# Reordering of the drain steps in the attention and mixture-of-experts pipeline: output transpose, gate exponential and gate-step interleave

A Trainium2 kernel in raw Bass, reviewed for correctness before it was run.

## The reference

~~~python
import numpy as np
import jax
import jax.numpy as jnp
def _softmax(x, axis=-1):
    return jax.nn.softmax(x, axis=axis)
def _gelu(x):
    return jax.nn.gelu(x, approximate=True)
def _silu(x):
    return jax.nn.silu(x)
def _sigmoid(x):
    return jax.nn.sigmoid(x)
def _layernorm(x, axis=-1, eps=1e-5):
    m = jnp.mean(x, axis=axis, keepdims=True)
    v = jnp.var(x, axis=axis, keepdims=True)
    return (x - m) / jnp.sqrt(v + eps)
def _scatter_add(tgt, idx, src, axis=0):
    return tgt.at[idx].add(src)
def _segment_sum(src, seg, n):
    return jax.ops.segment_sum(src, seg, n)
kernel_name = 'mk_conv_attn_hybrid_d2_conv_nchw128_3eaeef'
def setup_inputs(seed: int = 0):
    np.random.seed(seed)
    _w = jnp.asarray
    def _rec_inputs():
        import jax
        import jax.numpy as jnp
        _gk = jax.random.key(seed)
        x = -0.000929 + 1 * jax.random.normal(jax.random.fold_in(_gk, 1), (2, 128, 64, 64), jnp.float32)
        return x
    x = _rec_inputs()
    def _L0_conv_setup():
        import jax, jax.numpy as jnp
        import numpy as np
        B, DIM, H, W = (2, 128, 64, 64)
        DH, HEADS, K = (32, 4, 7)
        def _ln(x, g, b):
            mu = jnp.mean(x, -1, keepdims=True)
            var = jnp.mean((x - mu) ** 2, -1, keepdims=True)
            return (x - mu) * jax.lax.rsqrt(var + 1e-05) * g + b
        def _na2d(x, qkv_w, qkv_b, rpb, proj_w, proj_b):
            Bb, Hh, Ww, C = x.shape
            k = K
            qkv = (x @ qkv_w.T + qkv_b).reshape(Bb, Hh, Ww, 3, HEADS, DH).transpose(3, 0, 4, 1, 2, 5)
            q = qkv[0] * DH ** (-0.5)
            kt, vt = (qkv[1], qkv[2])
            def starts(n):
                return jnp.clip(jnp.arange(n) - k // 2, 0, n - k)
            nh = starts(Hh)[:, None] + jnp.arange(k)
            nw = starts(Ww)[:, None] + jnp.arange(k)
            ih = nh[:, None, :, None]
            iw = nw[None, :, None, :]
            Kw = kt[:, :, ih, iw, :]
            Vw = vt[:, :, ih, iw, :]
            attn = jnp.einsum('bnhwd,bnhwijd->bnhwij', q, Kw)
            bih = (nh - jnp.arange(Hh)[:, None] + (k - 1))[:, None, :, None]
            biw = (nw - jnp.arange(Ww)[:, None] + (k - 1))[None, :, None, :]
            attn = attn + rpb[:, bih, biw][None]
            attn = jax.nn.softmax(attn.reshape(Bb, HEADS, Hh, Ww, k * k), -1).reshape(Bb, HEADS, Hh, Ww, k, k)
            out = jnp.einsum('bnhwij,bnhwijd->bnhwd', attn, Vw)
            out = out.transpose(0, 2, 3, 1, 4).reshape(Bb, Hh, Ww, C)
            return out @ proj_w.T + proj_b
        key = jax.random.key(seed)
        ks = jax.random.split(key, 8)
        d = DIM
        w = lambda k_, sh: jax.random.normal(k_, sh, jnp.float32) * 0.02
        inp = {'x': jax.random.normal(ks[0], (B, DIM, H, W), jnp.float32)}
        inp.update(g1=jnp.ones(d), be1=jnp.zeros(d), g2=jnp.ones(d), be2=jnp.zeros(d), g3=jnp.ones(d), be3=jnp.zeros(d), g4=jnp.ones(d), be4=jnp.zeros(d))
        inp['qkv_w'] = w(ks[1], (3 * d, d))
        inp['qkv_b'] = jnp.zeros(3 * d)
        inp['rpb'] = w(ks[2], (HEADS, 2 * K - 1, 2 * K - 1))
        inp['proj_w'] = w(ks[3], (d, d))
        inp['proj_b'] = jnp.zeros(d)
        inp['w1'] = w(ks[4], (d, d))
        inp['bl1'] = jnp.zeros(d)
        inp['w2'] = w(ks[5], (d, d))
        inp['bl2'] = jnp.zeros(d)
        inp['w3'] = w(ks[6], (d, d))
        inp['bl3'] = jnp.zeros(d)
        return inp
    _L0_conv_all = _L0_conv_setup()
    _L0_conv_in = {k: v for k, v in _L0_conv_all.items() if k in ('g1', 'be1', 'g2', 'be2', 'g3', 'be3', 'g4', 'be4', 'qkv_w', 'qkv_b', 'rpb', 'proj_w', 'proj_b', 'w1', 'bl1', 'w2', 'bl2', 'w3', 'bl3', )}
    del _L0_conv_all
    def _L1_attn_setup():
        import jax, jax.numpy as jnp
        import numpy as np
        B, T, D = (4, 2048, 128)
        key = jax.random.key(seed)
        k1, k2, k3 = jax.random.split(key, 3)
        x = jax.random.normal(k1, (B, T, D), dtype=jnp.float32)
        lim = 1.0 / np.sqrt(D)
        W = jax.random.uniform(k2, (3 * D, D), dtype=jnp.float32, minval=-lim, maxval=lim)
        b = jax.random.uniform(k3, (3 * D,), dtype=jnp.float32, minval=-lim, maxval=lim)
        return {'x': x, 'W': W, 'b': b}
    _L1_attn_all = _L1_attn_setup()
    _L1_attn_in = {k: v for k, v in _L1_attn_all.items() if k in ('W', 'b', )}
    del _L1_attn_all
    def _L1_ffn_setup():
        import jax, jax.numpy as jnp
        import numpy as np
        B, N, D, C, E, K = (8, 8192, 128, 128, 8, 2)
        key = jax.random.key(seed)
        k0, k1, k2 = jax.random.split(key, 3)
        x = jax.random.normal(k0, (B, N, D), dtype=jnp.float32)
        router_w = jax.random.normal(k1, (D, E), dtype=jnp.float32) * 0.05
        router_b = jnp.zeros((E,), dtype=jnp.float32)
        expert_w = jax.random.normal(k2, (E, D, C), dtype=jnp.float32) * (1.0 / np.sqrt(D))
        expert_b = jnp.zeros((E, C), dtype=jnp.float32)
        return {'x': x, 'router_w': router_w, 'router_b': router_b, 'expert_w': expert_w, 'expert_b': expert_b}
    _L1_ffn_all = _L1_ffn_setup()
    _L1_ffn_in = {k: v for k, v in _L1_ffn_all.items() if k in ('router_w', 'router_b', 'expert_w', 'expert_b', )}
    del _L1_ffn_all
    return {
        "x": x,
        "L0_conv_g1": _L0_conv_in["g1"],
        "L0_conv_be1": _L0_conv_in["be1"],
        "L0_conv_g2": _L0_conv_in["g2"],
        "L0_conv_be2": _L0_conv_in["be2"],
        "L0_conv_g3": _L0_conv_in["g3"],
        "L0_conv_be3": _L0_conv_in["be3"],
        "L0_conv_g4": _L0_conv_in["g4"],
        "L0_conv_be4": _L0_conv_in["be4"],
        "L0_conv_qkv_w": _L0_conv_in["qkv_w"],
        "L0_conv_qkv_b": _L0_conv_in["qkv_b"],
        "L0_conv_rpb": _L0_conv_in["rpb"],
        "L0_conv_proj_w": _L0_conv_in["proj_w"],
        "L0_conv_proj_b": _L0_conv_in["proj_b"],
        "L0_conv_w1": _L0_conv_in["w1"],
        "L0_conv_bl1": _L0_conv_in["bl1"],
        "L0_conv_w2": _L0_conv_in["w2"],
        "L0_conv_bl2": _L0_conv_in["bl2"],
        "L0_conv_w3": _L0_conv_in["w3"],
        "L0_conv_bl3": _L0_conv_in["bl3"],
        "L1_attn_W": _L1_attn_in["W"],
        "L1_attn_b": _L1_attn_in["b"],
        "L1_ffn_router_w": _L1_ffn_in["router_w"],
        "L1_ffn_router_b": _L1_ffn_in["router_b"],
        "L1_ffn_expert_w": _L1_ffn_in["expert_w"],
        "L1_ffn_expert_b": _L1_ffn_in["expert_b"],
    }
def reference(x, L0_conv_g1, L0_conv_be1, L0_conv_g2, L0_conv_be2, L0_conv_g3, L0_conv_be3, L0_conv_g4, L0_conv_be4, L0_conv_qkv_w, L0_conv_qkv_b, L0_conv_rpb, L0_conv_proj_w, L0_conv_proj_b, L0_conv_w1, L0_conv_bl1, L0_conv_w2, L0_conv_bl2, L0_conv_w3, L0_conv_bl3, L1_attn_W, L1_attn_b, L1_ffn_router_w, L1_ffn_router_b, L1_ffn_expert_w, L1_ffn_expert_b):
    import jax
    import jax.numpy as jnp
    def _L0_conv_ref(x, g1, be1, g2, be2, g3, be3, g4, be4, qkv_w, qkv_b, rpb, proj_w, proj_b, w1, bl1, w2, bl2, w3, bl3):
        import jax, jax.numpy as jnp
        import numpy as np
        B, DIM, H, W = (2, 128, 64, 64)
        DH, HEADS, K = (32, 4, 7)
        def _ln(x, g, b):
            mu = jnp.mean(x, -1, keepdims=True)
            var = jnp.mean((x - mu) ** 2, -1, keepdims=True)
            return (x - mu) * jax.lax.rsqrt(var + 1e-05) * g + b
        def _na2d(x, qkv_w, qkv_b, rpb, proj_w, proj_b):
            Bb, Hh, Ww, C = x.shape
            k = K
            qkv = (x @ qkv_w.T + qkv_b).reshape(Bb, Hh, Ww, 3, HEADS, DH).transpose(3, 0, 4, 1, 2, 5)
            q = qkv[0] * DH ** (-0.5)
            kt, vt = (qkv[1], qkv[2])
            def starts(n):
                return jnp.clip(jnp.arange(n) - k // 2, 0, n - k)
            nh = starts(Hh)[:, None] + jnp.arange(k)
            nw = starts(Ww)[:, None] + jnp.arange(k)
            ih = nh[:, None, :, None]
            iw = nw[None, :, None, :]
            Kw = kt[:, :, ih, iw, :]
            Vw = vt[:, :, ih, iw, :]
            attn = jnp.einsum('bnhwd,bnhwijd->bnhwij', q, Kw)
            bih = (nh - jnp.arange(Hh)[:, None] + (k - 1))[:, None, :, None]
            biw = (nw - jnp.arange(Ww)[:, None] + (k - 1))[None, :, None, :]
            attn = attn + rpb[:, bih, biw][None]
            attn = jax.nn.softmax(attn.reshape(Bb, HEADS, Hh, Ww, k * k), -1).reshape(Bb, HEADS, Hh, Ww, k, k)
            out = jnp.einsum('bnhwij,bnhwijd->bnhwd', attn, Vw)
            out = out.transpose(0, 2, 3, 1, 4).reshape(Bb, Hh, Ww, C)
            return out @ proj_w.T + proj_b
        x = x.transpose(0, 2, 3, 1)
        r = x
        y = _ln(x, g1, be1)
        y = _na2d(y, qkv_w, qkv_b, rpb, proj_w, proj_b)
        y = _ln(y, g2, be2)
        y = y @ w1.T + bl1
        x = y + r
        r = x
        y = _ln(x, g3, be3)
        y = y @ w2.T + bl2
        y = jax.nn.relu(y)
        y = _ln(y, g4, be4)
        y = y @ w3.T + bl3
        x = y + r
        return x.transpose(0, 3, 1, 2)
    def _L1_attn_ref(x, W, b):
        import jax, jax.numpy as jnp
        import numpy as np
        B, T, D = (4, 2048, 128)
        Bx, Tx, Dx = x.shape
        qkv = (x @ W.T + b).reshape(Bx, Tx, 3, Dx)
        q, k, v = (qkv[:, :, 0], qkv[:, :, 1], qkv[:, :, 2])
        q = jax.nn.elu(q) + 1.0
        k = jax.nn.elu(k) + 1.0
        kv = jnp.einsum('bti,btj->btij', k, v)
        kv_cum = jnp.cumsum(kv, axis=1)
        k_cum = jnp.cumsum(k, axis=1)
        num = jnp.einsum('bti,btij->btj', q, kv_cum)
        den = jnp.einsum('bti,bti->bt', q, k_cum)[..., None] + 1e-06
        return num / den
    def _L1_ffn_ref(x, router_w, router_b, expert_w, expert_b):
        import jax, jax.numpy as jnp
        import numpy as np
        B, N, D, C, E, K = (8, 8192, 128, 128, 8, 2)
        router_probs = jax.nn.softmax(x @ router_w + router_b, axis=-1)
        top_p, top_i = jax.lax.top_k(router_probs, K)
        top_p = top_p / jnp.sum(top_p, axis=-1, keepdims=True)
        expert_out = jnp.einsum('bnd,edc->bnec', x, expert_w) + expert_b
        gathered = jnp.take_along_axis(expert_out, top_i[..., None], axis=2)
        return jnp.einsum('bnk,bnkc->bnc', top_p, gathered)
    def _gn(v, G=32, eps=1e-5):
        B_, C_, H_, W_ = v.shape
        g = v.reshape(B_, G, C_ // G, H_, W_)
        m = jnp.mean(g, axis=(2, 3, 4), keepdims=True)
        s = jnp.var(g, axis=(2, 3, 4), keepdims=True)
        return ((g - m) / jnp.sqrt(s + eps)).reshape(v.shape)
    def _ln_c(v, eps=1e-6):
        m = jnp.mean(v, axis=1, keepdims=True)
        s = jnp.var(v, axis=1, keepdims=True)
        return (v - m) / jnp.sqrt(s + eps)
    def _ln_t(v, eps=1e-5):
        m = jnp.mean(v, axis=-1, keepdims=True)
        s = jnp.var(v, axis=-1, keepdims=True)
        return (v - m) / jnp.sqrt(s + eps)
    def _to_tokens(v):
        B_, C_, H_, W_ = v.shape
        return v.reshape(B_, C_, H_ * W_).transpose(0, 2, 1)
    def _from_tokens(t, like):
        B_, C_, H_, W_ = like.shape
        return t.transpose(0, 2, 1).reshape(B_, C_, H_, W_)
    x = x + _L0_conv_ref(_gn(x), L0_conv_g1, L0_conv_be1, L0_conv_g2, L0_conv_be2, L0_conv_g3, L0_conv_be3, L0_conv_g4, L0_conv_be4, L0_conv_qkv_w, L0_conv_qkv_b, L0_conv_rpb, L0_conv_proj_w, L0_conv_proj_b, L0_conv_w1, L0_conv_bl1, L0_conv_w2, L0_conv_bl2, L0_conv_w3, L0_conv_bl3)
    t = _to_tokens(x)
    t = t + _L1_attn_ref(_ln_t(t), L1_attn_W, L1_attn_b)
    t = t + _L1_ffn_ref(_ln_t(t), L1_ffn_router_w, L1_ffn_router_b, L1_ffn_expert_w, L1_ffn_expert_b)
    x = _from_tokens(t, x)
    return x
_drawn_inputs = setup_inputs
def setup_inputs(seed=0):
    import zlib
    import numpy as np
    out = dict(_drawn_inputs(seed))
    spreads = {'L0_conv_g1': (1.0, 0.6),
     'L0_conv_be1': (0.0, 0.339),
     'L0_conv_g2': (1.0, 0.2),
     'L0_conv_be2': (0.0, 0.1),
     'L0_conv_g3': (1.0, 0.2),
     'L0_conv_be3': (0.0, 0.1),
     'L0_conv_g4': (1.0, 0.2),
     'L0_conv_be4': (0.0, 0.1),
     'L0_conv_qkv_b': (0.0, 0.1),
     'L0_conv_proj_b': (0.0, 0.1),
     'L0_conv_bl1': (0.0, 0.1),
     'L0_conv_bl2': (0.0, 0.1),
     'L0_conv_bl3': (0.0, 0.1),
     'L1_ffn_router_b': (0.0, 0.1),
     'L1_ffn_expert_b': (0.0, 0.1)}
    factors = {'L0_conv_rpb': 37.475}
    for name, (base, spread) in spreads.items():
        noise = np.random.default_rng([zlib.crc32(name.encode()), seed]).standard_normal(out[name].shape)
        drawn = base * np.exp(spread * noise) if base else spread * noise
        out[name] = jnp.asarray(drawn.astype(out[name].dtype))
    for name, factor in factors.items():
        out[name] = (out[name] * factor).astype(out[name].dtype)
    return out
~~~

## The kernel before

This version passed the check below.

Parts that the change does not touch are left out, as marked.

~~~python
from contextlib import ExitStack
import numpy as np
import concourse.bass as bass
from concourse import mybir
F32 = mybir.dt.float32
BF16 = mybir.dt.bfloat16
ALU = mybir.AluOpType
ACT = mybir.ActivationFunctionType
AX_X = mybir.AxisListType.X
B, C, H, W = 2, 128, 64, 64
TOK = H * W
HEADS, DH, K = 4, 32, 7
GROUPS = 32
NE = 8
P = 128
R = K // 2
QR, QC = 4, 8
KR, KC = QR + 2 * R, QC + 2 * R
NK = KR * KC
PW = W + 2 * R
PADT = 4
YH = H + 2 * PADT
KH = H + 2 * R
CHR = 8
CHK = CHR * KC
NCH = YH // CHR
STRIPS = W // QC
NSTRIP = B * STRIPS
TILES = H // QR
PAIRS = TILES // 2
NQ = QR * QC
BLK = 512
BROWS = BLK // W
NBLK = B * TOK // BLK
T = BLK // P
FAR = -1.0e30
VEC = ["g1", "be1", "g2", "be2", "g3", "be3", "g4", "be4", "bq", "bk", "bv", "bp", "bl1", "bl3", "lbq", "lbk"]
VI = {n: i for i, n in enumerate(VEC)}
ROWS = ["bp", "bl2", "lbv"]
BIAS = ["p", "z1", "z2", "v"]
# ... lines 41 to 50 left out
def build(nc, x, kept, prep, rows, rpb, laT, expw, rw, rb, expb, out):
    ctx = ExitStack()
    with ctx:
        names = {}
        def sb(stack, name, shape, dt=F32):
            return stack.enter_context(nc.sbuf_tensor(name, shape, dt))
        def ps(stack, name, shape=(P, 512), dt=F32):
            return stack.enter_context(nc.psum_tensor(name, list(shape), dt))
        def sem(name):
            assert name not in names
            names[name] = ctx.enter_context(nc.semaphore(name))
            return names[name]
        passed = {n: sem(f"passed_{n}") for n in ("dve", "pool")}
        X = sb(ctx, "X", [P, B, TOK])
# ... lines 65 to 73 left out
        WPZ = sb(ctx, "WPZ", [P, P])
# ... lines 75 to 78 left out
        LW = sb(ctx, "LW", [P, 3, P])
        EW = sb(ctx, "EW", [P, NE * P])
        RW = sb(ctx, "RW", [P, NE])
        RB = sb(ctx, "RB", [P, NE])
        EBX = sb(ctx, "EBX", [T * NE, T, P])
# ... lines 84 to 89 left out
        Y = sb(ctx, "Y", [P, B, YH, PW])
        attn_mem = ctx.enter_context(ExitStack())
        KEY = sb(attn_mem, "KEY", [P, B, KH, PW])
        WQ = sb(attn_mem, "WQ", [P, P])
        WK = sb(attn_mem, "WK", [P, P])
        WV = sb(attn_mem, "WV", [P, P])
        bq = sb(attn_mem, "bq", [P, 1])
        bk = sb(attn_mem, "bk", [P, 1])
        Q = sb(attn_mem, "Q", [P, B, TILES, HEADS, NQ])
        tab = sb(attn_mem, "tab", [P, 3, 3, NK])
        with ExitStack() as mem:
# ... lines 101 to 109 left out
            XPARTS = 2
# ... lines 111 to 126 left out
            TA = [ps(mem, f"TA{i}") for i in range(4)]
            TB = [ps(mem, f"TB{i}") for i in range(B)]
            KP = [ps(mem, f"KP{i}") for i in range(B)]
            PREP = KP
# ... lines 131 to 134 left out
            cdram = nc.dram_tensor("column_bias", [3, HEADS, QC, 2 * K - 1, KC], F32, kind="Internal").ap()
            tdram = nc.dram_tensor("bias_table", [3, 3, HEADS, QR, QC, NK], F32, kind="Internal").ap()
# ... lines 137 to 293 left out
            def _(dve):
                dve.wait_ge(kept_in, 16)
                dve.wait_ge(prep_ready, 16)
                def gain(dst, src, g, scale=None):
                    a = (scale, ALU.mult) if scale is not None else (None, ALU.bypass)
                    nc.vector.tensor_scalar(dst, src, vec[:, VI[g]:VI[g] + 1], a[0], ALU.mult, a[1]).then_inc(w_scaled, 1)
# ... lines 300 to 390 left out
                dve.wait_ge(table_in, 48)
                nc.vector.tensor_scalar(tab[:], tab[:], -1.0, None, ALU.mult).then_inc(table_neg, 1)
            @block.tensor
            def _(pe):
# ... lines 395 to 455 left out
        with ExitStack() as mem:
            ystrip = sb(mem, "ystrip", [P, B, YH, KC])
            tcur = sb(mem, "tcur", [P, B, 3, NK])
            V = sb(mem, "V", [CHK, B, NCH, P])
            S = sb(mem, "S", [P, 2, 2, NK])
            smin = sb(mem, "smin", [P, 2, 2])
            E = sb(mem, "E", [P, 2, 2, NK])
# ... lines 463 to 465 left out
            FR = sb(mem, "FR", [P, 2, KC + 2 * skip])
            frames = FR[:, :, KC:].rearrange("p s (t n) -> p s t n", n=skip)[:, :, :, 0:NK]
            PT = sb(mem, "PT", [CHK, 2, 2, 2, P])
            SP = [ps(mem, f"SP{i}") for i in range(2)]
            PP = [ps(mem, f"PP{i}") for i in range(2)]
            OP = [ps(mem, f"OP{i}") for i in range(2)]
            QV = [ps(mem, f"QV{i}") for i in range(2)]
            VG = 3
            VBANK = (1, 1, 0)
# ... lines 475 to 503 left out
            def _(pool):
                nc.gpsimd.memset(FR[:], 0.0).then_inc(frames_zero, 1)
                def table(i, par, d, rc):
                    s, b, m = strip_at(i, par, d)
                    if exists(s):
                        cls = (s > 0) + (s > STRIPS - 2) if isinstance(s, int) else (s + 7) // 8 + (s + 1) // 8
                        wait(pool, scored, 2 * PAIRS * (m - 1))
                        settle(pool, passed["pool"])
# ... lines 512 to 532 left out
            def _(dve):
# ... lines 534 to 538 left out
                def store_q(i, par, d, h):
                    s, b, m = strip_at(i, par, d)
                    if exists(s):
# ... lines 542 to 544 left out
                        nc.vector.tensor_scalar(Q[hs, b, :, h, :], QV[0][hs, :].rearrange("p (t q) -> p t q", q=NQ),
                                                bq[hs, :], None, ALU.add).then_inc(q_ready, 1)
                def score(i, par, p, d):
                    s, b, m, pp, g = pair_at(i, par, p, d)
                    if exists(s):
# ... lines 550 to 553 left out
                        for t in range(2):
                            tile = 2 * pp + t
                            rc = 0 if tile == 0 else 2 if tile == TILES - 1 else 1
                            nc.vector.tensor_tensor_reduce(
                                S[:, pp % 2, t, :], SP[pp % 2][:, t * NK:(t + 1) * NK], tcur[:, b, rc, :], 1.0, 3.0e38,
# ... lines 559 to 583 left out
            def _(act):
# ... lines 585 to 609 left out
                def store_attn(i, par, d):
                    s, b, m = strip_at(i, par, d)
                    if exists(s):
                        wait(act, pv_done, PAIRS * (m + 1))
                        wait(act, strip_ready, m + 3 if not isinstance(m, int) else min(m + 3, NSTRIP))
                        nc.scalar.activation(Y[:, b, PADT:PADT + H, bass.ds(s * QC + R, QC)],
                                             OP[b][:].rearrange("p (r c) -> p r c", c=QC), ACT.Copy).then_inc(attn_stored, 1)
# ... lines 617 to 632 left out
            def _(pe):
# ... lines 634 to 640 left out
                def values(i, par, d, group):
                    s, b, m = strip_at(i, par, d)
                    if exists(s):
                        if group == 2:
                            wait(pe, q_ready, HEADS * (m + 1))
                        else:
                            wait(pe, v_ready, 3 * m + group)
                        for c in range(VG):
# ... lines 649 to 706 left out
        with ExitStack() as mem:
            per = {}
            def counter(name, n=1):
                s = sem(name)
                per[name] = (s, n)
                return s
            def done(eng, name, m, n=None):
                s, each = per[name]
                m = min(m, NBLK - 1) if isinstance(m, int) else m
                wait(eng, s, each * m + (each if n is None else n))
            def two(name, shape=(BLK,)):
                return sb(mem, name, [P, B, *shape])
# ... lines 719 to 726 left out
            den, rden = two("den", (T,)), two("rden", (T,))
            td, osum = one("td"), one("osum")
            tdT, base, acc, oT = (two(n) for n in ("tdT", "base", "acc", "oT"))
            prod = sb(mem, "prod", [P, 2, 4, P])
            half = sb(mem, "half", [P, 2, 2, P])
# ... lines 732 to 738 left out
            NORMS = {2: "p", 3: "x1", 4: "u", 5: "t0", 6: "t1"}
# ... lines 740 to 745 left out
            G = [ps(mem, f"G{i}") for i in range(5)]
            M = [ps(mem, f"M{i}") for i in range(2)]
            SPS = ps(mem, "SPS")
            state_zero = sem("state_zero")
            stored = [sem(f"stored{b}") for b in range(B)]
            for name, n in dict(a_copied=1, r_made=1, x_made=1, rt_made=1, rT_ready=1, z1_made=1, xt_made=1, x1_ready=T, x1b_ready=1,
                                xn_ready=T, xn_turned=1, xnT_ready=1, z2_made=1, u_ready=1, u_turned=1, uT_ready=1,
                                z3_made=1, t0_ready=T, p_made=1, tn_ready=T, tn_turned=1, tnT_ready=1, q_made=1,
                                k_made3=1, v_made=1, e_ready=4, v_stored=1, f_ready=2, k_turned=1, kt_ready=1,
                                a_made=1, a_masked=1, num_made=T, state_made=T, state_ready=T, den_ready=2, rden_ready=1,
                                t1_ready=T, td_ready=T, td_turned=1, tdT_ready=1, logits_made=1, gated=1, e2_ready=1,
                                gate_steps=18, g_turned=1, gT_ready=1, eb_made=1, moe_made=2 * T, prods=4 * T, sums=2 * T,
                                chain=4 * T, base_ready=1, osum_ready=1, o_turned=1, oT_ready=1).items():
                counter(name, n)
            for k in NORMS:
                counter(f"stats{k}", T)
                counter(f"mv{k}", T)
                counter(f"ve{k}", 2 if k in nb else 1)
                counter(f"rs{k}", 1)
            for k in nb:
                counter(f"nb{k}", 1)
            inc = lambda ins, name: ins.then_inc(per[name][0], 1)
            tile = lambda t: slice(t * P, (t + 1) * P)
            NPAIR = NBLK // B
            LAG = dict(pre=0, a=1, b=2, e=3, c=4, g=5, d=6, h=7, o=8)
            PEEL = 5
# ... lines 772 to 778 left out
            def stream(i, par, name):
                j, b = shift(i, par - LAG[name])
                return (j, b, B * j + b) if exists(j) else None
            def over(i, par, name="c"):
                return isinstance(i, int) and 2 * i + par - LAG[name] >= NBLK
            def router_bank(i, par):
                return G[0] if over(i, par) else G[3]
            def expert_banks(i, par, t):
                return (G[1], G[2]) if over(i, par) and t % 2 else (M[0], M[1])
            block = mem.enter_context(nc.Block())
            @block.sync
            def _(sp):
                def steps(i):
                    for par in range(2):
                        if s := stream(i, par, "o"):
                            j, b, m = s
                            done(sp, "oT_ready", m)
                            sp.dma_start(out[b][:, bass.ds(j * BLK, BLK)], oT[:, b, :]).then_inc(stored[b], 16)
                over_blocks(sp, steps)
                for b in range(B):
                    sp.wait_ge(stored[b], 16 * NPAIR)
            @block.gpsimd
            def _(pool):
# ... lines 802 to 818 left out
                def sums(s, t):
                    if s:
# ... lines 821 to 823 left out
                        done(pool, "sums", m, 2 * t + 1)
                        done(pool, "osum_ready", m - 2)
                        inc(tt(psum4[:, b, tile(t)], half[:, t % 2, 0, :], half[:, t % 2, 1, :], ALU.add), "sums")
                def steps(i):
                    for par in range(2):
# ... lines 829 to 843 left out
                        if h:
                            j, b, m = h
                            done(pool, "chain", m)
                            done(pool, "sums", m)
                            done(pool, "o_turned", m - 1)
                            inc(tt(osum[:, b, :], acc[:, b, :], psum4[:, b, :], ALU.add), "osum_ready")
                pool.wait_ge(preset, 5)
                over_blocks(pool, steps)
            @block.scalar
            def _(act):
                copy = lambda dst, src: nc.scalar.activation(dst, src, ACT.Copy)
                def apply(k, s, dst, src, name, reader, tiles=range(T)):
                    if s:
# ... lines 857 to 861 left out
                                                     bias=nb[k][:, b, t:t + 1], scale=rs[k][:, b, t:t + 1]), name)
                def evacuate(s, dst, src, made, name, reader, depth=1):
                    if s:
                        j, b, m = s
                        done(act, made, m)
                        done(act, reader, m - depth)
                        inc(copy(dst[:, b, :], src[:]), name)
                def experts(s, t, bank):
                    if s:
                        j, b, m = s
                        done(act, "gated", m)
                        done(act, "moe_made", m, 2 * t + 1)
                        if t >= 2:
                            done(act, "sums", m, 2 * (t - 2) + 1)
                        else:
                            done(act, "sums", m - 1, 2 * (t + 2) + 1)
                        for e in range(4):
                            inc(nc.scalar.activation(prod[:, t % 2, e, :], bank[:, tile(e)], ACT.Copy,
                                                     scale=gate[:, b, t, e:e + 1]), "prods")
                def features(s, n, bank, made, bias, e, r):
                    if s:
                        j, b, m = s
                        bias = vec[:, VI[bias]:VI[bias] + 1]
                        done(act, made, m)
                        done(act, "f_ready", m - 1)
                        inc(nc.scalar.activation(e[:, b, :], bank[:], ACT.Exp, bias=bias), "e_ready")
                        inc(nc.scalar.activation(r[:, b, :], bank[:], ACT.Relu, bias=bias), "e_ready")
                def gate_exp(s):
                    if s:
                        j, b, m = s
                        done(act, "gate_steps", m, 13)
                        done(act, "gated", m - 2)
                        inc(nc.scalar.activation(e2[:, b, :], gap[:, b, :], ACT.Exp), "e2_ready")
                def running(s, tiles):
                    if s:
                        j, b, m = s
                        for t in tiles:
                            done(act, "state_made", m, t + 1)
                            done(act, "num_made", m, t)
                            inc(copy(state[:, b, (t + 1) % 2, :], SPS[:, b * (P + 1):(b + 1) * (P + 1)]), "state_ready")
                def steps(i):
                    for par in range(2):
                        pre, a, b_, e, c, g, d, h, o = (stream(i, par, n) for n in LAG)
                        evacuate(b_, rT, G[0], "rt_made", "rT_ready", "x1_ready")
                        if over(i, par):
                            evacuate(d, tdT, router_bank(i, par), "td_turned", "tdT_ready", "moe_made", depth=2)
                        if not over(i, par - 1):
                            gate_exp(h)
                        running(g, (0,))
                        evacuate(e, xnT, G[2], "xn_turned", "xnT_ready", "z2_made")
                        running(g, (1,))
                        apply(5, c, tn, t0, "tn_ready", "tn_turned", (0, 1))
                        if e:
                            j, b, m = e
                            done(act, "z2_made", m)
                            done(act, "u_turned", m - 1)
                            done(act, "stats4", m - 1)
                            inc(nc.scalar.activation(u[:, b, :], G[2][:], ACT.Relu), "u_ready")
                        if h:
                            j, b, m = h
                            done(act, "g_turned", m)
                            done(act, "eb_made", m - 2)
                            inc(copy(gateT[:, b, :], M[1][0:T * NE, 0:P]), "gT_ready")
                        if o:
                            j, b, m = o
                            done(act, "o_turned", m)
                            wait(act, stored[b], 16 * j)
                            inc(copy(oT[:, b, :], G[4][:]), "oT_ready")
                        apply(5, c, tn, t0, "tn_ready", "tn_turned", (2, 3))
                        running(g, (2, 3))
                        experts(h, 0, expert_banks(i, par, 0)[0])
                        evacuate(e, uT, G[2], "u_turned", "uT_ready", "z3_made")
                        evacuate(c, tnT, G[0], "tn_turned", "tnT_ready", "v_made")
                        apply(3, b_, xn, x1, "xn_ready", "xn_turned")
                        experts(h, 1, expert_banks(i, par, 1)[0])
                        features(c, 0, G[0], "q_made", "lbq", eq, rq)
                        if not over(i, par):
                            evacuate(d, tdT, router_bank(i, par), "td_turned", "tdT_ready", "moe_made", depth=2)
                        features(c, 1, G[1], "k_made3", "lbk", ek, rk)
                        apply(6, g, td, t1, "td_ready", "td_turned")
                        experts(h, 2, expert_banks(i, par, 2)[0])
                        if over(i, par):
                            gate_exp(d)
                        if c:
                            j, b, m = c
                            done(act, "v_made", m)
                            done(act, "num_made", m - 2)
                            inc(copy(va[:, b, :, 0:P], G[4][:].rearrange("p (t n) -> p t n", t=T)), "v_stored")
                        evacuate(c, kt, G[0], "k_turned", "kt_ready", "state_made")
                        experts(h, 3, expert_banks(i, par, 3)[0])
                act.wait_ge(preset, 5)
                over_blocks(act, steps)
            @block.vector
            def _(dve):
                tt, stt, ts = nc.vector.tensor_tensor, nc.vector.scalar_tensor_tensor, nc.vector.tensor_scalar
                def stats(k, s, src, made, between=lambda: None):
                    if s:
                        j, b, m = s
                        done(dve, made, m)
                        done(dve, f"mv{k}", m - 2)
                        for t in range(T):
                            inc(nc.vector.bn_stats(bn[k][:, b, t, :], src(b, t)), f"stats{k}")
                            between()
                        done(dve, f"nb{k}" if k in nb else f"rs{k}", m - 2)
                        done(dve, f"stats{k}", m)
                        settle(dve, passed["dve"])
                        for t in range(T):
                            inc(nc.vector.bn_aggr(mvs[k][:, b, t, :], bn[k][:, b, t, :]), f"mv{k}")
                def experts(s, t, bank, between=lambda: None):
                    if s:
                        j, b, m = s
                        done(dve, "moe_made", m, 2 * t + 2)
                        done(dve, "gated", m)
                        done(dve, "base_ready", m)
                        done(dve, "osum_ready", m - 2)
                    for e in range(4):
                        if s:
                            if e:
                                done(dve, "chain", m, 4 * t + e)
                            inc(stt(acc[:, b, tile(t)], bank[:, tile(e)], gate[:, b, t, 4 + e:5 + e],
                                    (acc if e else base)[:, b, tile(t)], ALU.mult, ALU.add), "chain")
                        between()
                def gating(s, n, bank=None):
                    if not s:
                        return
                    j, b, m = s
                    wide = lambda v: v[:, b, :].unsqueeze(2).broadcast_to([P, T, NE])
                    def pick(n, logits, top, same, weight, best, chosen):
                        if n == 0:
# ... lines 991 to 998 left out
                    if n == 0:
# ... lines 1000 to 1002 left out
                        ins = tt(lg[:, b], bank[:, 0:T * NE].rearrange("p (t e) -> p t e", t=T),
                                 RB[:].unsqueeze(1).broadcast_to([P, T, NE]), ALU.add)
                    else:
                        done(dve, "gate_steps", m, n)
                    if 1 <= n <= 5:
# ... lines 1008 to 1024 left out
                        ins = tt(gb[:, b], second[:, b], wide(g2), ALU.mult)
                    elif n == 18:
                        done(dve, "prods", m - 2)
                        done(dve, "g_turned", m - 2)
                        done(dve, "chain", m - 2)
                        inc(tt(gate[:, b], ga[:, b], gb[:, b], ALU.add), "gated")
                        return
                    inc(ins, "gate_steps")
                LATE = 13
                def features(s, n, e, r, f):
                    if s:
                        j, b, m = s
                        done(dve, "e_ready", m, 2 * n + 2)
                        done(dve, "a_made", m - 1)
                        done(dve, "num_made", m - 1)
                        inc(stt(f[:, b, :], e[:, b, :], 1.0, r[:, b, :], ALU.min, ALU.add), "f_ready")
                def steps(i):
                    for par in range(2):
                        pre, a, b_, e, c, g, d, h, o = (stream(i, par, n) for n in LAG)
                        late = [] if over(i, par - 1) else list(range(LATE, per["gate_steps"][1] + 1))
                        last = per["gate_steps"][1] + 1 if over(i, par) else LATE
                        n = 0
                        def gate_step():
                            nonlocal n
                            if n < last:
                                gating(d, n, router_bank(i, par))
                                n += 1
                        early_gate_step = gate_step if over(i, par) else lambda: None
                        def late_gate_step():
                            if late:
                                gating(h, late.pop(0))
                        if b_:
                            j, b, m = b_
                            done(dve, "rT_ready", m)
                            done(dve, "z1_made", m)
                            done(dve, "rs2", m)
                            done(dve, "xn_ready", m - 2)
                            done(dve, "x1b_ready", m - 2)
                        for t in range(T):
                            if b_:
                                inc(stt(x1[:, b, tile(t)], G[1][:, tile(t)], rs[2][:, b, t:t + 1], rT[:, b, tile(t)],
                                        ALU.mult, ALU.add), "x1_ready")
                            late_gate_step()
                        stats(3, b_, lambda b, t: x1[:, b, tile(t)], "x1_ready", late_gate_step)
                        while late:
                            late_gate_step()
                        if a:
                            j, b, m = a
                            done(dve, "rt_made", m - 1)
                            inc(ts(rslot2[:, b, :], X[:, b, bass.ds(j * BLK, BLK)], gn_scale[:, b:b + 1],
                                   res_bias[:, b:b + 1], ALU.mult, ALU.add), "r_made")
                        if pre:
                            j, b, m = pre
                            done(dve, "z1_made", m - 2)
                            inc(nc.vector.tensor_copy(aslot[:, b, :].rearrange("p (r c) -> p r c", c=W),
                                                      Y[:, b, bass.ds(j * BROWS + PADT, BROWS), R:R + W]), "a_copied")
                        if h:
# ... lines 1082 to 1084 left out
                            inc(tt(base[:, b, :], t1[:, b, :], M[1][:], ALU.add), "base_ready")
                        stats(4, e, lambda b, t: u[:, b, tile(t)], "u_ready")
                        if g:
                            j, b, m = g
# ... lines 1089 to 1094 left out
                            done(dve, "den_ready", m)
                            done(dve, "t1_ready", m - 2)
                            inc(nc.vector.reciprocal(rden[:, b, :], den[:, b, :]), "rden_ready")
                            done(dve, "rden_ready", m)
                            done(dve, "base_ready", m - 2)
                            done(dve, "td_ready", m - 2)
                            for t in range(T):
                                bank, at = (G[3], G[4])[t // 2], (t % 2) * (P + 1)
                                inc(stt(t1[:, b, tile(t)], bank[:, at:at + P], rden[:, b, t:t + 1], t0[:, b, tile(t)],
                                        ALU.mult, ALU.add), "t1_ready")
                        experts(h, 0, expert_banks(i, par, 0)[1], early_gate_step)
                        stats(6, g, lambda b, t: t1[:, b, tile(t)], "t1_ready")
                        if e:
                            j, b, m = e
# ... lines 1109 to 1113 left out
                            done(dve, "x1b_ready", m)
                            done(dve, "t1_ready", m - 2)
                            for t in range(T):
                                inc(stt(t0[:, b, tile(t)], G[2][:, tile(t)], rs[4][:, b, t:t + 1], x1b[:, b, tile(t)],
                                        ALU.mult, ALU.add), "t0_ready")
                        experts(h, 1, expert_banks(i, par, 1)[1], early_gate_step)
                        stats(5, e, lambda b, t: t0[:, b, tile(t)], "t0_ready")
                        features(c, 0, eq, rq, qf)
                        features(c, 1, ek, rk, kf)
                        experts(h, 2, expert_banks(i, par, 2)[1], gate_step)
                        stats(2, a, lambda b, t: G[2][:, tile(t)], "p_made", gate_step)
                        while n < 8:
                            gate_step()
                        if c:
                            j, b, m = c
                            done(dve, "a_made", m)
                            done(dve, "num_made", m - 1)
                            inc(tt(am[:, b, :].rearrange("p (t n) -> p t n", t=T),
                                   G[1][:].rearrange("p (t n) -> p t n", t=T),
                                   causal.unsqueeze(1).broadcast_to([P, T, P]), ALU.mult), "a_masked")
                        experts(h, 3, expert_banks(i, par, 3)[1], gate_step)
                        gate_step()
                        gate_step()
                        gate_step()
                        while n < last:
                            gate_step()
                dve.wait_ge(lw_in, 64)
                dve.wait_ge(preset, 5 + NE)
                over_blocks(dve, steps)
            @block.tensor
            def _(pe):
# ... lines 1145 to 1149 left out
                def linear(bank, src, b, w, last=True):
                    for t in range(T):
                        ins = mm(bank[:, tile(t)], src[:, b, tile(t)], w, start=False, stop=True, skip_group_check=True)
                    return ins
                def turned(s, bank, src, ready, released, name):
                    if s:
                        j, b, m = s
# ... lines 1157 to 1161 left out
                def experts(s, t, banks, spare):
                    if s:
                        j, b, m = s
                        done(pe, "tdT_ready", m)
                        n = 4 * max(t - 1, 0) if spare else 4 * t
                        done(pe, "prods", m, n)
                        inc(mm(banks[0][:], tdT[:, b, tile(t)], EW[:, 0:BLK], start=True, stop=True), "moe_made")
# ... lines 1169 to 1178 left out
                def num(s, tiles):
                    if s:
                        j, b, m = s
                        mine = slice(b * (P + 1), (b + 1) * (P + 1))
                        for t in tiles:
                            out = (G[3], G[4])[t // 2][:, (t % 2) * (P + 1):(t % 2 + 1) * (P + 1)]
                            mm(out, am[:, b, tile(t)], va[:, b, t, :], start=True, stop=False)
                            if t:
                                done(pe, "state_ready", m, t)
                            else:
                                done(pe, "state_ready", m - 1)
                            inc(mm(SPS[:, mine], kt[:, b, tile(t)], va[:, b, t, :], start=False, stop=True,
                                   skip_group_check=True), "state_made")
                            inc(mm(out, qf[:, b, tile(t)], state[:, b, t % 2, :], start=False, stop=True), "num_made")
                def steps(i):
                    for par in range(2):
                        pre, a, b_, e, c, g, d, h, o = (stream(i, par, n) for n in LAG)
                        turned(b_, G[0], rslot2, "r_made", lambda m: done(pe, "kt_ready", m - 3), "rt_made")
                        turned(e, G[2], xn, "xn_ready", lambda m: done(pe, "stats2", m + 1), "xn_turned")
                        if b_:
                            j, b, m = b_
                            done(pe, "a_copied", m)
                            done(pe, "a_masked", m - 3)
                            bias(G[1], "z1")
                            inc(linear(G[1], aslot, b, WPZ[:]), "z1_made")
                        if over(i, par) and d:
                            for name in ("kt_ready", "a_masked", "v_stored", "t0_ready"):
                                done(pe, name, NBLK - 1)
                            done(pe, "gate_steps", d[2] - 1, 1)
                            turned(d, G[0], td, "td_ready", lambda m: None, "td_turned")
                            logits(d, G[0])
                        if g:
                            j, b, m = g
                            done(pe, "kt_ready", m)
                            done(pe, "a_masked", m)
                            done(pe, "v_stored", m)
                            done(pe, "gate_steps", m - 2, 1)
                        num(g, (0, 1))
                        if e:
                            j, b, m = e
                            done(pe, "xnT_ready", m)
                            bias(G[2], "z2")
                            inc(linear(G[2], xnT, b, W2[:]), "z2_made")
                        if h:
                            j, b, m = h
                            done(pe, "gated", m)
                            done(pe, "chain", m - 1)
                            inc(turn(M[1][0:T * NE, 0:P], gate[:, b].rearrange("p t e -> p (t e)"), ident), "g_turned")
                        turned(o, G[4], osum, "osum_ready", lambda m: done(pe, "v_stored", m + 3), "o_turned")
                        if h:
                            j, b, m = h
                            done(pe, "gT_ready", m)
                            inc(mm(M[1][:], gateT[:, b, :], EBX[:].rearrange("p t n -> p (t n)"), start=True, stop=True),
                                "eb_made")
                        if g:
                            done(pe, "oT_ready", g[2] - 3)
                        num(g, (2, 3))
                        experts(h, 0, expert_banks(i, par, 0), over(i, par))
                        turned(e, G[2], u, "u_ready", lambda m: None, "u_turned")
                        turned(c, G[0], tn, "tn_ready", lambda m: done(pe, "rT_ready", m + 2), "tn_turned")
                        turned(e, G[1], xslot, "x_made", lambda m: done(pe, "x1_ready", m + 1), "xt_made")
                        if e:
                            j, b, m = e
                            done(pe, "uT_ready", m)
                            for t in range(T):
                                ins = mm(G[2][:, tile(t)], uT[:, b, tile(t)], W3[:], start=True, stop=True)
                            inc(ins, "z3_made")
                        experts(h, 1, expert_banks(i, par, 1), over(i, par))
                        if c:
                            j, b, m = c
                            done(pe, "tnT_ready", m)
                            inc(mm(G[0][:], LW[:, 0, :], tnT[:, b, :], start=True, stop=True), "q_made")
                        if not over(i, par):
                            turned(d, G[3], td, "td_ready", lambda m: done(pe, "t1_ready", m + 1), "td_turned")
                        if c:
                            j, b, m = c
                            done(pe, "x1b_ready", m + 1)
                            inc(mm(G[1][:], LW[:, 1, :], tnT[:, b, :], start=True, stop=True), "k_made3")
                        experts(h, 2, expert_banks(i, par, 2), over(i, par))
                        if not over(i, par):
                            logits(d, G[3])
                        if c:
                            j, b, m = c
                            done(pe, "t1_ready", m - 1)
                            bias(G[4], "v")
                            inc(linear(G[4], tnT, b, LW[:, 2, :]), "v_made")
                        if a:
# ... lines 1266 to 1270 left out
                            inc(linear(G[2], aslot, b, WP), "p_made")
                        turned(c, G[0], kf, "f_ready", lambda m: None, "k_turned")
                        if c:
                            j, b, m = c
                            for t in range(T):
                                ins = mm(G[1][:, tile(t)], kf[:, b, tile(t)], qf[:, b, tile(t)], start=True, stop=True)
                            inc(ins, "a_made")
                        experts(h, 3, expert_banks(i, par, 3), over(i, par))
                pe.wait_ge(lw_in, 64)
                pe.wait_ge(ebx_in, 64)
# ... lines 1281 to 1290 left out
def kernel(**inputs):
# ... lines 1292 to 1296 left out
    col = {**{n: g[L0 + n] for n in ("g1", "be1", "g2", "be2", "g3", "be3", "g4", "be4", "bl1", "bl3")},
           "bq": qkvb[0:C], "bk": qkvb[C:2 * C], "bv": qkvb[2 * C:], "bp": g[L0 + "proj_b"],
           "lbq": lab[0:C], "lbk": lab[C:2 * C]}
    side = lambda ws: np.stack([w.T for w in ws], axis=1)
    arrays = {
        "x": g["x"].reshape(B, C, TOK),
        "kept": np.concatenate([np.stack([col[n] for n in VEC], axis=1), g[L0 + "proj_w"].T, constants()], axis=1),
        "prep": side(np.split(g[L0 + "qkv_w"], 3) + [g[L0 + "w1"], g[L0 + "w2"], g[L0 + "w3"], g[L0 + "proj_w"].T]),
        "rows": np.stack([g[L0 + "proj_b"], g[L0 + "bl2"], lab[2 * C:]])[None],
        "rpb": g[L0 + "rpb"],
        "laT": side(np.split(g[L1 + "attn_W"], 3)),
# ... lines 1308 to 1314 left out
    args = {k: nc.dram_tensor("in_" + k, v.shape, mybir.dt.from_np(v.dtype), kind="ExternalInput").ap()
            for k, v in arrays.items()}
    out = nc.dram_tensor("out", (B, C, TOK), F32, kind="ExternalOutput").ap()
# ... lines 1318 to 1321 left out
~~~

## The change

The last steps of the 16-block software pipeline have fewer stages alive, so the order that suits the steady state leaves engines waiting there. The change moves the output transpose on the tensor engine, and its copy on the scalar engine, behind the first expert group. It issues the gate exponential at points that fit the drain better, and runs two gate steps after each accumulation of `experts(h, 0)` and `experts(h, 1)` instead of one. The steady-state order is kept through the `over(...)` tests.

~~~diff
--- before.py
+++ after.py
@@ -885,8 +885,14 @@
                         done(act, made, m)
                         done(act, "f_ready", m - 1)
                         inc(nc.scalar.activation(e[:, b, :], bank[:], ACT.Exp, bias=bias), "e_ready")
                         inc(nc.scalar.activation(r[:, b, :], bank[:], ACT.Relu, bias=bias), "e_ready")
+                def store_o(s):
+                    if s:
+                        j, b, m = s
+                        done(act, "o_turned", m)
+                        wait(act, stored[b], 16 * j)
+                        inc(copy(oT[:, b, :], G[4][:]), "oT_ready")
                 def gate_exp(s):
                     if s:
                         j, b, m = s
                         done(act, "gate_steps", m, 13)
@@ -904,11 +910,13 @@
                         pre, a, b_, e, c, g, d, h, o = (stream(i, par, n) for n in LAG)
                         evacuate(b_, rT, G[0], "rt_made", "rT_ready", "x1_ready")
                         if over(i, par):
                             evacuate(d, tdT, router_bank(i, par), "td_turned", "tdT_ready", "moe_made", depth=2)
-                        if not over(i, par - 1):
+                        if not over(i, par, "b"):
                             gate_exp(h)
                         running(g, (0,))
+                        if over(i, par, "b") and not over(i, par - 1):
+                            gate_exp(h)
                         evacuate(e, xnT, G[2], "xn_turned", "xnT_ready", "z2_made")
                         running(g, (1,))
                         apply(5, c, tn, t0, "tn_ready", "tn_turned", (0, 1))
                         if e:
@@ -921,28 +929,27 @@
                             j, b, m = h
                             done(act, "g_turned", m)
                             done(act, "eb_made", m - 2)
                             inc(copy(gateT[:, b, :], M[1][0:T * NE, 0:P]), "gT_ready")
-                        if o:
-                            j, b, m = o
-                            done(act, "o_turned", m)
-                            wait(act, stored[b], 16 * j)
-                            inc(copy(oT[:, b, :], G[4][:]), "oT_ready")
+                        if not over(i, par):
+                            store_o(o)
                         apply(5, c, tn, t0, "tn_ready", "tn_turned", (2, 3))
                         running(g, (2, 3))
                         experts(h, 0, expert_banks(i, par, 0)[0])
+                        if over(i, par):
+                            store_o(o)
                         evacuate(e, uT, G[2], "u_turned", "uT_ready", "z3_made")
                         evacuate(c, tnT, G[0], "tn_turned", "tnT_ready", "v_made")
                         apply(3, b_, xn, x1, "xn_ready", "xn_turned")
                         experts(h, 1, expert_banks(i, par, 1)[0])
+                        if over(i, par):
+                            gate_exp(d)
                         features(c, 0, G[0], "q_made", "lbq", eq, rq)
                         if not over(i, par):
                             evacuate(d, tdT, router_bank(i, par), "td_turned", "tdT_ready", "moe_made", depth=2)
                         features(c, 1, G[1], "k_made3", "lbk", ek, rk)
                         apply(6, g, td, t1, "td_ready", "td_turned")
                         experts(h, 2, expert_banks(i, par, 2)[0])
-                        if over(i, par):
-                            gate_exp(d)
                         if c:
                             j, b, m = c
                             done(act, "v_made", m)
                             done(act, "num_made", m - 2)
@@ -1048,9 +1055,12 @@
                             nonlocal n
                             if n < last:
                                 gating(d, n, router_bank(i, par))
                                 n += 1
-                        early_gate_step = gate_step if over(i, par) else lambda: None
+                        def early_gate_step():
+                            if over(i, par):
+                                gate_step()
+                                gate_step()
                         def late_gate_step():
                             if late:
                                 gating(h, late.pop(0))
                         if b_:
@@ -1223,9 +1233,10 @@
                             j, b, m = h
                             done(pe, "gated", m)
                             done(pe, "chain", m - 1)
                             inc(turn(M[1][0:T * NE, 0:P], gate[:, b].rearrange("p t e -> p (t e)"), ident), "g_turned")
-                        turned(o, G[4], osum, "osum_ready", lambda m: done(pe, "v_stored", m + 3), "o_turned")
+                        if not over(i, par):
+                            turned(o, G[4], osum, "osum_ready", lambda m: done(pe, "v_stored", m + 3), "o_turned")
                         if h:
                             j, b, m = h
                             done(pe, "gT_ready", m)
                             inc(mm(M[1][:], gateT[:, b, :], EBX[:].rearrange("p t n -> p (t n)"), start=True, stop=True),
@@ -1233,8 +1244,10 @@
                         if g:
                             done(pe, "oT_ready", g[2] - 3)
                         num(g, (2, 3))
                         experts(h, 0, expert_banks(i, par, 0), over(i, par))
+                        if over(i, par):
+                            turned(o, G[4], osum, "osum_ready", lambda m: done(pe, "t1_ready", NBLK - 1), "o_turned")
                         turned(e, G[2], u, "u_ready", lambda m: None, "u_turned")
                         turned(c, G[0], tn, "tn_ready", lambda m: done(pe, "rT_ready", m + 2), "tn_turned")
                         turned(e, G[1], xslot, "x_made", lambda m: done(pe, "x1_ready", m + 1), "xt_made")
                         if e:
~~~

## The check

The check is the build for the chip, then a run in the instruction-level simulator with its race detector on. The run must end, and the outputs must be finite and agree with the reference within bounds. The ways it can end:

A. it passes
B. a data race: two accesses to the same memory (SBUF, PSUM or DRAM) that nothing orders, a PSUM bank conflict among them
C. a semaphore race: a wait that different increments can meet, or an increment or clear that is not ordered with a wait and can change what the wait sees
D. deadlock or hang: instructions wait on each other for ever, whether the build finds the cycle, the simulator stops, or the run times out
E. NaN or inf turns up in an output or on the way
F. wrong values: finite, but they differ from the reference by more than the check allows
G. a read of memory that was never written or still holds another tile's data, or an access out of bounds
H. the build refuses the kernel: no space, an operand or instruction that the hardware rules do not allow, or a check of the builder such as low-precision accumulation
I. the chip stops the program with an error

## The review, before the run

**Numbering.** Let s = 2i + par. `NBLK` is 16, and a stage works on block s − LAG. `over(i, par)` uses LAG c = 4, so it is true from s = 20. `over(i, par, "b")` is true from s = 18. At s = 20 the live stages are g = 15, d = 14, h = 13 and o = 12; c is already gone. Thus s = 20 is an `over` step in which g still exists, and only that step has both.

**Least trusted place: PE around `num(g, (2, 3))` at s = 20.**
- The early `turned(o, G[4], ...)` is now under `if not over(i, par)`, so it is skipped at s = 20.
- PE then reaches the unchanged lines `if g: done(pe, "oT_ready", g[2] - 3)`. With g[2] = 15 this asks for block 12. `oT_ready` counts one per block, so the wait is for 13.
- Blocks 0 to 11 were stored by s = 19, which gives 12. The 13th increment is `store_o(o)` for block 12.
- `store_o` waits on `done(act, "o_turned", m)` with m = 12. Its only producer is the new `turned(o, ...)`, which PE issues after `num(g, (2, 3))` and `experts(h, 0, ...)`, behind the wait itself.
- PE therefore waits on an increment that depends on its own later instruction. In the old order the transpose of o = g − 3 came before this wait in the same step, so the wait was satisfiable.

The other engines cannot break the cycle:
- ACT stops at `running(g, (2, 3))`, since the third `state_made` of block 15 is never issued. It does not even reach `store_o`.
- DVE stops before t1 of block 15, whose numerators for tiles 2 and 3 never arrive.
- Pool and SP then starve.

The old wait protected G[4] from being overwritten by `num` before ACT had copied the transpose. With the order reversed it should not apply in the `over` step. The new release, `done(pe, "t1_ready", NBLK - 1)`, is the proper guard for the reversed order, but the old one remains.

**Other changed places.**
- `gate_exp(h)` coverage: up to s = 17 at the old place, and s = 18 to 20 after `running(g, (0,))`. From s = 21, `gate_exp(d)` of the step before has covered the block. Each block is done once. In the register loop `over` is False, so the order is unchanged.
- `gate_exp(h)` after `running(g, (0,))`: this needs the first `state_made` of g. PE's waits before it are on results of earlier steps or on the tdT copy, which ACT issues first. There is no cycle with DVE's late step 13.
- Two early gate steps: after `experts(h, 0)` n is 8, and step 13 falls in the third gap of `experts(h, 1)`. It needs `e2_ready` of d, which ACT now issues after its own `experts(h, 1)`. That call reads the first bank, and PE's spare pair for odd t frees it from DVE's pending chain. The number of steps still stops at `last` = 19.
- G[4] between successive o blocks in the drain: `osum_ready(m)` needs all `sums(m)`, hence all `prods(m)`. The last of those follow `store_o(m − 1)` in ACT's order, also at the new place. This is safe.
- G[4] between num and the transpose: `t1_ready` for block 15 follows the den and numerator reads. This is safe.
- `oT` reuse: `wait(act, stored[b], 16 * j)` moved intact into `store_o`.
- Shapes, dtypes, allocations and arithmetic are unchanged, so a build refusal, NaN or wrong values have no new source. Steps before s = 20 move only `gate_exp`, so no race is expected to be reported before the stop.

Chances: A 2%, B 1%, C 1%, D 94%, E 0.5%, F 0.5%, G 0.5%, H 0.3%, I 0.2%.

Forecast: D.

## The result

The version deadlocked.

~~~text
DeadlockException: Deadlock detected!
simulate(): machine quiescent with 29 timeline(s) still parked — deadlock:
  core 0 I-10927: parked on DeviceAcquire { device: Engine { engine: PE, component: WAIT_STAGE }, role: OTHER, parts: DeviceParts { mask: 65535, mode: 0 } }
  core 0 I-10927: parked on SemWait { wait: SyncWait { sync_type: semaphore, id: 229, ant_name: Some("oT_ready"), wait_mode: sem_ge_imm, wait_value: Some(13), wait_reg: None }, receive_overhead_ns: 29 }
  core 0 I-10929: parked on DeviceAcquire { device: Engine { engine: PE, component: WAIT_STAGE }, role: OTHER, parts: DeviceParts { mask: 65535, mode: 0 } }
  core 0 I-10930: parked on DeviceAcquire { device: Engine { engine: PE, component: WAIT_STAGE }, role: OTHER, parts: DeviceParts { mask: 65535, mode: 0 } }
  core 0 I-10931: parked on DeviceAcquire { device: Engine { engine: PE, component: WAIT_STAGE }, role: OTHER, parts: DeviceParts { mask: 65535, mode: 0 } }
  core 0 I-10933: parked on DeviceAcquire { device: Engine { engine: PE, component: WAIT_STAGE }, role: OTHER, parts: DeviceParts { mask: 65535, mode: 0 } }
  core 0 I-10934: parked on DeviceAcquire { device: Engine { engine: PE, component: WAIT_STAGE }, role: OTHER, parts: DeviceParts { mask: 65535, mode: 0 } }
  core 0 I-10936: parked on DeviceAcquire { device: Engine { engine: PE, component: WAIT_STAGE }, role: OTHER, parts: DeviceParts { mask: 65535, mode: 0 } }
  core 0 I-4132: parked on SemWait { wait: SyncWait { sync_type: semaphore, id: 229, ant_name: Some("oT_ready"), wait_mode: sem_ge_imm, wait_value: Some(13), wait_reg: None }, receive_overhead_ns: 0 }
  core 0 I-5067: parked on SemWait { wait: SyncWait { sync_type: semaphore, id: 247, ant_name: Some("mv6"), wait_mode: sem_ge_imm, wait_value: Some(64), wait_reg: None }, receive_overhead_ns: 8 }
  core 0 I-6369: parked on SemWait { wait: SyncWait { sync_type: semaphore, id: 207, ant_name: Some("state_made"), wait_mode: sem_ge_imm, wait_value: Some(63), wait_reg: None }, receive_overhead_ns: 4 }
  core 0 I-8951: parked on SemWait { wait: SyncWait { sync_type: semaphore, id: 206, ant_name: Some("num_made"), wait_mode: sem_ge_imm, wait_value: Some(64), wait_reg: None }, receive_overhead_ns: 11 }
  Core 0: PE waits for ACT, ACT waits for PE.
  The program has branches, so an instruction said to be still to come may never run.
  Core 0: PE is stuck at I-10927 (Matmult, kernel.py:1195): oT_ready (Sem229) is 12 and must be >= 13. ACT I-6383 (Activation, kernel.py:854) would add 1, but comes 10 instructions after I-6369, where ACT is stuck; 3 more instructions would add to it.
[cut]
~~~

## The repair

A later version passed the same check. Against the failing version:

~~~diff
--- before.py
+++ after.py
@@ -1236,19 +1236,19 @@
                             inc(turn(M[1][0:T * NE, 0:P], gate[:, b].rearrange("p t e -> p (t e)"), ident), "g_turned")
                         if not over(i, par):
                             turned(o, G[4], osum, "osum_ready", lambda m: done(pe, "v_stored", m + 3), "o_turned")
                         if h:
                             j, b, m = h
                             done(pe, "gT_ready", m)
                             inc(mm(M[1][:], gateT[:, b, :], EBX[:].rearrange("p t n -> p (t n)"), start=True, stop=True),
                                 "eb_made")
                         if g:
-                            done(pe, "oT_ready", g[2] - 3)
+                            done(pe, "oT_ready", g[2] - (4 if over(i, par) else 3))
                         num(g, (2, 3))
                         experts(h, 0, expert_banks(i, par, 0), over(i, par))
                         if over(i, par):
                             turned(o, G[4], osum, "osum_ready", lambda m: done(pe, "t1_ready", NBLK - 1), "o_turned")
                         turned(e, G[2], u, "u_ready", lambda m: None, "u_turned")
                         turned(c, G[0], tn, "tn_ready", lambda m: done(pe, "rT_ready", m + 2), "tn_turned")
                         turned(e, G[1], xslot, "x_made", lambda m: done(pe, "x1_ready", m + 1), "xt_made")
                         if e:
                             j, b, m = e
~~~

## Why

The fault is a wait on the tensor engine that the change left in place while moving the transpose its increment depends on behind it.

**Step numbers.** Let s = 2i + par. A stage works on block s − LAG, and `over(i, par)` is true from s = 20, because `LAG` of c is 4 and `NBLK` is 16. At s = 20, g is block 15, d is 14, h is 13 and o is 12. From s = 21 there is no g. So s = 20 is the only step in which `over(i, par)` holds and g is live.

**PE order at s = 20 after the change.**
1. The early `turned(o, G[4], ...)` is skipped by `if not over(i, par):`.
2. `done(pe, "oT_ready", g[2] - 3)` asks for block 12. The counter rises by one per block and `done` adds `each`, so the wait is for 13.
3. `num(g, (2, 3))`.
4. `experts(h, 0, ...)`.
5. The new `turned(o, G[4], osum, "osum_ready", ..., "o_turned")` for block 12.

**ACT order at s = 20.** `running(g, (2, 3))`, then `experts(h, 0, ...)`, then `store_o(o)`. `store_o` is the only code that raises `oT_ready`. Blocks 0 to 11 give 12.

The wait at 2 needs the copy of block 12. That copy waits for `o_turned`, which PE produces at 5, behind its own wait. A second cycle runs through ACT. The copy stands behind `running(g, (2, 3))`, which needs `state_made` from PE's item 3, also behind the wait. Either cycle alone is enough.

**The message agrees number for number.**
- PE is stuck with `oT_ready (Sem229) is 12 and must be >= 13`.
- The parked `state_made` value is 63 = 4·15 + 3, which is `done(act, "state_made", m, t + 1)` for block 15 and t = 2. ACT I-6383, which would add 1, comes 10 instructions after I-6369, the instruction parked on that value.
- "3 more instructions would add to it" fits blocks 13, 14 and 15.
- `num_made` 64 and `mv6` 64 are the full counts for block 15.
- The other park on `oT_ready` 13 fits `done(sp, "oT_ready", m)` for block 12. The parked lines for these last three do not name their engines.

Before the change, the transpose of block 12 preceded the wait on PE, and ACT's copy preceded `running(g, (2, 3))`. The wait of 13 could then be met.

**The repair.** One line changes: `g[2] - (4 if over(i, par) else 3)`. At s = 20 it asks for block 11, a count of 12, which ACT reaches at s = 19. PE itself already waits for that count at s = 19, where g is 14 and 14 − 3 is 11. The repaired wait therefore asks for nothing new at s = 20, and both cycles are gone.

This is a cure, not a silencing. The old wait kept `num` from overwriting G[4] before the transpose of the same step had been copied out. In the drain the order is reversed, so that hazard no longer exists there. The opposite one, the transpose overwriting numerators still being read, is held by `done(pe, "t1_ready", NBLK - 1)`, which the failing version already had. The repaired version passed the check with the race detector on.

The repair leaves the other edits alone: the moved `gate_exp`, the doubled `early_gate_step` and the new place of `store_o`. All of them passed together with it. Dropping the wait outright in the `over` step should also work, by the count above; not run. The results do not show whether the new order saves any time.

## On a chip

The fault would hang on a chip as well, since by the code PE waits for an increment that depends on its own later instruction, whatever the timing. The Trainium skill's page "Debugging Trainium Hangs" names unsatisfiable semaphore waits as a cause of kernel hangs; nothing was run on a chip.

## The review in hindsight

The forecast was right, and so was the cause. The deciding step was to number the pipeline, find that s = 20 is the one step with both `over` and g, and put values into the unchanged `done(pe, "oT_ready", g[2] - 3)`: 13 wanted, 12 available. The message shows exactly that pair.

The review then listed the PE calls in code order and saw `turned(o, ...)` behind the wait. It also predicted where ACT would stop, "the third `state_made` of block 15 is never issued", which the parked value of 63 confirms. "It does not even reach `store_o`" names the second cycle, the one that the tool reports as PE waiting for ACT and ACT for PE.

Its remark that the old wait "should not apply in the `over` step" agrees with the repair, whose lowered wait is already met at s = 19. The places it cleared (`gate_exp`, the doubled gate steps, the new guard on G[4]) stand unchanged in the version that passed.

## What to carry to other kernels

When a producer is moved later on an in-order engine, search that engine's code between the old and the new place for waits that depend on it, including unchanged waits on a semaphore that another engine raises in reply. A wait that guards reuse of a buffer encodes an order of two users; if the order is swapped, that wait has to be lowered, dropped or replaced where the swap applies, and the opposite order has to be checked for a guard of its own. In a software pipeline, work out the count at the boundary step where the new branch first applies while older stages are still live.
